# A change to a kernel

A Trainium2 kernel in raw Bass. Each change is traced through the code before it is run; then its result is given, and at the end why.

## The inputs

The reference program's inputs, by name, type and shape:

~~~text
L0_attn_hidden_states: float32 [8, 256, 256]
L0_attn_Wq: float32 [2048, 256]
L0_attn_Wk: float32 [512, 256]
L0_attn_Wv: float32 [512, 256]
L0_attn_Wo: float32 [256, 2048]
L0_attn_bo: float32 [256]
L0_ffn_Wg: float32 [8, 256, 256]
L0_ffn_Wu: float32 [8, 256, 256]
L0_ffn_Wd: float32 [8, 256, 256]
L0_ffn_Ga: float32 [2, 256, 64]
L0_ffn_Gb: float32 [2, 64, 256]
L0_ffn_Ua: float32 [2, 256, 64]
L0_ffn_Ub: float32 [2, 64, 256]
L0_ffn_Da: float32 [2, 256, 64]
L0_ffn_Db: float32 [2, 64, 256]
L0_ffn_Wr: float32 [256, 8]
L0_ffn_temperature: float32 [1]
L1_attn_Wq: float32 [256, 192]
L1_attn_Wk: float32 [256, 192]
L1_attn_Wv: float32 [256, 384]
L1_attn_Wa: float32 [256, 6]
L1_attn_Wb: float32 [256, 6]
L1_attn_Wg: float32 [256, 384]
L1_attn_Wo: float32 [384, 256]
L1_attn_conv_wq: float32 [192, 4]
L1_attn_conv_wk: float32 [192, 4]
L1_attn_conv_wv: float32 [384, 4]
L1_attn_A_log: float32 [6]
L1_attn_dt_bias: float32 [6]
L1_attn_norm_weight: float32 [64]
L1_ffn_gate_W: float32 [6, 256]
L1_ffn_W1: float32 [6, 256, 176]
L1_ffn_b1: float32 [6, 176]
L1_ffn_W2: float32 [6, 176, 256]
L1_ffn_b2: float32 [6, 256]
~~~

## The kernel

This version passes the check below. Parts that the changes do not touch are left out, as marked.

~~~python
import math
from contextlib import ExitStack
import concourse.bass as bass
from concourse import mybir
from concourse.alu_op_type import AluOpType as ALU
ACT = mybir.ActivationFunctionType
F32 = mybir.dt.float32
BF16 = mybir.dt.bfloat16
F32R = mybir.dt.float32r
I32 = mybir.dt.int32
AX_X = mybir.AxisListType.X
P = 128
BATCH, SEQ, HID = 8, 256, 256
# ... lines 14 to 24 left out
        def sb(name, shape, dt=F32):
            return ctx.enter_context(nc.sbuf_tensor(name, shape, dt))
# ... lines 27 to 69 left out
        def sb(name, shape, dt=F32):
            return ctx.enter_context(nc.sbuf_tensor("ln_" + name, shape, dt))
# ... lines 72 to 76 left out
        self.xnT = [first_xnT]
# ... lines 78 to 94 left out
    def root(self, act, S):
        nc = self.nc
        nc.scalar.preload_act_table_set("natural_log_exp_and_others")
        act.wait_ge(S["ln_var_ready"], 1)
        nc.scalar.activation(self.lnv[:], self.veps[:], ACT.Ln).then_inc(S["ln_root_ready"], 1)
        act.wait_ge(S["ln_root_ready"], 1)
        nc.scalar.activation(self.r0[:], self.lnv[:], ACT.Exp, scale=-0.5).then_inc(S["ln_root_ready"], 1)
# ... lines 102 to 133 left out
def attention(nc, r, ahead, next_weights, hidden, w_q, w_k, w_v, w_o, b_o):
    with ExitStack() as ctx:
        def sb(name, shape, dt=F32):
            return ctx.enter_context(nc.sbuf_tensor("a_" + name, shape, dt))
        def sem(name):
            return ctx.enter_context(nc.semaphore("a_" + name))
        ps = ctx.enter_context(nc.psum_tensor("a_ps", [P, 8, 512], F32))
# ... lines 141 to 146 left out
        wo = next_weights.raw[:, 1].rearrange("p e c f -> p (e c f)").rearrange("p (h n) -> p h n", n=HID)
# ... lines 148 to 165 left out
        scores_ready, max_ready, exp_ready, probs_ready = [
            sem(s) for s in ("scores_ready", "max_ready", "exp_ready", "probs_ready")]
# ... lines 168 to 176 left out
        with nc.sbuf_tensor("a_raw", [P, len(BLOCKS_AT), DC, WCOLS], F32) as raw, nc.Block() as block:
# ... lines 178 to 381 left out
                    def queries(h):
                        if h > BETWEEN:
                            pe.wait_ge(out_taken, min(GROUP_TILES, h - BETWEEN + 2))
                        project(KV_JOBS + h, h * HD)
                    def scores(h):
                        pe.wait_ge(proj_taken, KV_JOBS + h + 1)
                        for b in range(GROUP_BATCHES):
                            if h >= 1:
                                pe.wait_ge(exp_ready, 2 * (h - 1) + b + 1)
                            q, k = qT[:, h % 2, :], kT[:, h // REP, :]
                            diagonals = ps[:, SC[b], 0:4 * P].rearrange("p (s k) -> p s k", k=P)[:, 0:3:2, :]
                            nc.tensor.matmul(diagonals, r.ident_bf[:], r.causal_bf[:], start=True, stop=False,
                                             skip_group_check=True)
                            nc.tensor.matmul(ps[:, SC[b], 0:P], q[:, chunk(b, 0)], k[:, chunk(b, 0)],
                                             start=False, stop=True, skip_group_check=True)
                            nc.tensor.matmul(ps[:, SC[b], P:QW], q[:, chunk(b, 1)],
                                             k[:, 2 * b * P:(2 * b + 2) * P], start=False, stop=True,
                                             skip_group_check=True).then_inc(scores_ready, 1)
# ... lines 400 to 460 left out
NE, FE, RANK, NLORA = 8, 256, 64, 2
# ... lines 462 to 466 left out
class GateUpWeights:
    def __init__(self, nc, ctx, Wg, Wu):
        self.sources = (Wg, Wu)
        self.raw = ctx.enter_context(nc.sbuf_tensor("gate_up_raw", [P, 2, NE, DC, FE], F32))
# ... lines 471 to 474 left out
def experts(nc, r, ahead, gate_up_weights, Wd, Ga, Gb, Ua, Ub, Da, Db, Wr, temperature):
    with ExitStack() as ctx:
        def sb(name, shape, dt=F32):
            return ctx.enter_context(nc.sbuf_tensor("b_" + name, shape, dt))
        def sem(name):
            return ctx.enter_context(nc.semaphore("b_" + name))
        ps = ctx.enter_context(nc.psum_tensor("b_ps", [P, 8, 512], F32))
# ... lines 482 to 491 left out
        silu, product = [
            raw[:, 0].rearrange("p e c f -> p (e c f)")[:, k * FC * GROUP:(k + 1) * FC * GROUP].rearrange(
                "p (m t) -> p m t", t=GROUP) for k in range(2)]
        TE = [P, GROUP_TILES, NE]
        z, zone, ez, dist, zw, fb = [sb(s, TE) for s in ("z", "zone", "ez", "dist", "zw", "fb")]
        eq, key, first, second, rest, raw_w = [sb(s, TE) for s in ("eq", "key", "first", "second", "rest", "raw_w")]
# ... lines 498 to 584 left out
        wd = before_rounds.enter_context(nc.sbuf_tensor("b_wd", [P, NE, FC, HID], F32))
# ... lines 586 to 838 left out
DH, DK, DV = 6, 32, 64
KEYS, VALS = DH * DK, DH * DV
TAPS = 4
SUB = 16
BLOCKS = P // SUB
HALVES = SEQ // P
UNITS = DH * HALVES
# ... lines 846 to 854 stand in the diff
    NAMES = "ln_chained ln_var_ready ln_r0_ready ln_xn_ready ln_turned ln_copied ln_summed"
    def __init__(self, nc, ctx):
        def sb(name, shape):
            return ctx.enter_context(nc.sbuf_tensor("all_" + name, shape, F32))
# ... lines 859 to 866 left out
        self.xnT = sb("xnT", [P, DC, TOKENS])
# ... lines 868 to 902 left out
    def root(self, act, part, first, end):
        nc = self.nc
        act.wait_ge(self.var_ready, part + 1)
        nc.scalar.activation(self.lnv[:, first:end], self.veps[:, first:end], ACT.Ln).then_inc(self.r0_ready, 1)
        act.wait_ge(self.r0_ready, 2 * part + 1)
        nc.scalar.activation(self.r0[:, first:end], self.lnv[:, first:end], ACT.Exp, scale=-0.5
                             ).then_inc(self.r0_ready, 1)
# ... lines 910 to 935 left out
EARLY_TILES = 3 * GROUP_TILES
# ... lines 937 to 948 left out
def at(name, b, v):
    return b * PER_BATCH[name] + v
def delta(nc, r, n, w_q, w_k, w_v, w_a, w_b, w_g, w_o, conv_q, conv_k, conv_v, a_log, dt_bias, norm_weight):
    with ExitStack() as ctx:
        def sb(name, shape, dt=F32):
            return ctx.enter_context(nc.sbuf_tensor("c_" + name, shape, dt))
        def sem(name):
            return ctx.enter_context(nc.semaphore("c_" + name))
        ps = ctx.enter_context(nc.psum_tensor("c_ps", [P, 8, 512], F32))
        win = sb("win", [P, DC, 2 * KEYS + VALS])
        wgate = sb("wgate", [P, DC, VALS])
        wab = sb("wab", [P, DC, 2 * DH])
        wo = sb("wo", [P, VALS // P, HID])
        taps = sb("taps", [P, len(JOBS), TAPS])
# ... lines 963 to 968 stand in the diff
        head_ones = sb("head_ones", [P, P])
        own = sb("own", [P, DH, DV])
        ident2 = sb("ident2", [P, HALVES, P])
        urep = sb("urep", [P, SUB, UNITS, SUB])
        inv = sb("inv", [P, UNITS, SUB + 1])
        xnT = n.xnT
# ... lines 975 to 978 left out
        chan = sb("chan", [P, len(JOBS), SEQ])
        square = sb("square", [P, QK_JOBS, SEQ])
        a_all = sb("a_all", [P, DH, SEQ])
        kq = sb("kq", [P, 2, 2, SEQ])
        g_all = sb("g_all", [P, 2, P])
        gates_loaded, loaded, masks = [sem(x) for x in ("gates_loaded", "loaded", "masks")]
        S = {x: sem(x) for x in PER_BATCH}
        def load_weights(sp):
            def row(a, m):
                return a.rearrange("(a n) -> a n", a=1).to_broadcast([P, m])
            for dst, src in ((wab[:, :, 0:DH], w_a.rearrange("(c p) n -> p c n", p=P)),
# ... lines 990 to 1000 stand in the diff
                     (normw[0:DV, :], norm_weight.rearrange("(v a) -> v a", a=1)),
                     (normw[DV:P, :], norm_weight.rearrange("(v a) -> v a", a=1))]
            for dst, src in loads:
                sp.dma_start(dst, src).then_inc(loaded, 16)
            assert len(loads) == LOADS
# ... lines 1006 to 1016 stand in the diff
                                    pattern=[[-DK, P // DK], [0, DK]], channel_multiplier=1).then_inc(masks, 1)
            pool.wait_ge(masks, 2)
            nc.gpsimd.affine_select(out=blocks[:], in_=blocks[:], compare_op=ALU.is_ge, fill=0.0, base=SUB - 1,
                                    pattern=[[SUB, BLOCKS]], channel_multiplier=-1)
            nc.gpsimd.affine_select(out=head_ones[:], in_=head_ones[:], compare_op=ALU.is_ge, fill=0.0,
                                    base=DK - 1, pattern=[[DK, P // DK], [0, DK]],
                                    channel_multiplier=-1).then_inc(masks, 1)
# ... lines 1024 to 1030 stand in the diff
                 ).then_inc(signal, 16)
    for h in range(DH):
        rows = slice((h % 4) * DK, (h % 4 + 1) * DK)
        cols = slice(h * P, (h + 1) * P)
        sp.dma_start(g_all[rows, h // 4, :], g_dram[batch, cols].to_broadcast([DK, P])).then_inc(signal, 16)
SPREADS = 16 * (1 + DH)
class Channels:
    def __init__(self, nc, S, ps, banks, win, taps, chan, square, xnT):
        self.nc, self.S, self.ps, self.banks = nc, S, ps, banks
        self.win, self.taps, self.chan, self.square, self.xnT = win, taps, chan, square, xnT
# ... lines 1041 to 1045 left out
    def job(self, pe, b, j):
        nc, S = self.nc, self.S
        col, m = JOBS[j]
        if self.banks[j // 2] in self.banks[0:j // 2]:
            pe.wait_ge(S["conv_step"], at("conv_step", b, (TAPS - 1) * 2 * (self.banks.index(self.banks[j // 2]) + 1)))
        for c in range(DC):
            mm = nc.tensor.matmul(self.place(j), self.win[:, c, col:col + m], self.xnT[:, c, b * SEQ:(b + 1) * SEQ],
                                  start=(c == 0), stop=(c == DC - 1))
        mm.then_inc(S["job_ready"], 1)
    def tap(self, act, b, j):
        m = JOBS[j][1]
        act.wait_ge(self.S["job_ready"], at("job_ready", b, self.through(j)))
        self.nc.scalar.activation(self.chan[0:m, j, :], self.place(j), ACT.Copy,
                                  scale=self.taps[0:m, j, TAPS - 1:TAPS]).then_inc(self.S["tap_ready"], 1)
# ... lines 1060 to 1069 left out
    def silu(self, act, b, j):
        m = JOBS[j][1]
        act.wait_ge(self.S["conv_step"], at("conv_step", b, (TAPS - 1) * (j + 1)))
        self.nc.scalar.activation(self.chan[0:m, j, :], self.chan[0:m, j, :], ACT.Silu
                                  ).then_inc(self.S["silu_done"], 1)
    def squares(self, pool, b, j):
        m = JOBS[j][1]
# ... lines 1077 to 1083 stand in the diff
    blocks, even_neg, odd_neg, off_blocks, head_ones, own, ident2, urep, inv = consts
    with ExitStack() as ctx:
        def sb(name, shape, dt=F32):
            return ctx.enter_context(nc.sbuf_tensor("cd_" + name, shape, dt))
# ... lines 1088 to 1097 left out
        ab_ready, a_pre, exps_ready, a_in, a_ready, aT_ready, chained, scanned, stored, rate = [
# ... lines 1099 to 1105 stand in the diff
                load_weights(sp)
                sp.wait_ge(scanned, BATCH + 1)
                sp.dma_start(a_dram.rearrange("b (h t) -> h b t", h=DH),
                             aT[:].rearrange("h (b k) p -> h b (k p)", b=BATCH)).then_inc(stored, 16)
# ... lines 1110 to 1114 left out
            def _(act):
# ... lines 1116 to 1124 left out
                act.wait_ge(a_pre, 1)
# ... lines 1126 to 1139 stand in the diff
                make_masks(pool)
                pool.wait_ge(loaded, 16 * LOADS)
                nc.gpsimd.tensor_tensor(wo[:].rearrange("p c n -> p (c n)"), wo[:].rearrange("p c n -> p (c n)"),
# ... lines 1143 to 1146 left out
            def _(pe):
                pe.wait_ge(gates_loaded, 16 * GATE_LOADS)
                for g in range(GROUPS):
# ... lines 1150 to 1157 left out
                    if g + 2 < GROUPS:
# ... lines 1159 to 1172 stand in the diff
                def link(ins):
# ... lines 1174 to 1227 left out
                dve.wait_ge(scanned, BATCH)
                nc.vector.memset(aT[:, :, 0:1], 0.0).then_inc(scanned, 1)
                for q in range(CONVS // 2, CONVS):
# ... lines 1231 to 1237 stand in the diff
            return ctx.enter_context(nc.sbuf_tensor("cb_" + name, shape, dt))
        WIDE = DV + DK
        SET = VALS + WIDE
        WIDES = (DH - 1) * WIDE
        rnorm = sb("rnorm", [P, QK_JOBS, SEQ])
# ... lines 1243 to 1250 left out
        aq = sb("aq", [P, 2, UNITS, 2, P])
# ... lines 1252 to 1260 left out
        ms = sb("ms", [P, HALVES, DH, 1])
        oT = r.first_xnT[:].rearrange("p c t -> p (c t)")[:, 0:HALVES * VALS].rearrange(
# ... lines 1263 to 1269 stand in the diff
        LAST = BATCH - 1
        channels = Channels(nc, S, ps, JOB_BANKS, win, taps, chan, square, xnT)
        def head_cols(h):
            return slice(h * DV, (h + 1) * DV)
        def half_cols(k):
            return slice(k * P, (k + 1) * P)
        def rights(s):
            if s:
# ... lines 1278 to 1292 stand in the diff
            eng.tensor_tensor(
# ... lines 1294 to 1298 left out
        def run(b, f, *args):
            if 0 <= b < BATCH:
                f(b, *args)
        def inside(b):
            return 0 <= b < BATCH
        with nc.Block() as block:
            @block.sync
            def _(sp):
                for c in range(1, BATCH):
                    m = c - 1
                    sp.wait_ge(S["e_ready"], at("e_ready", m, DH))
                    sp.wait_ge(S["kqg_ready"], at("kqg_ready", m, 2))
                    spread_decays(nc, sp, a_dram, g_dram, a_all, g_all, slice(c, c + 1), S["a_spread"])
# ... lines 1312 to 1320 stand in the diff
                    if m >= 2:
                        pool.wait_ge(S["o_ready"], at("o_ready", m - 2, 2))
                    for hs in range(2):
                        nc.gpsimd.tensor_tensor(kqg[:, m % 2, hs], kq[:, hs, :, P:SEQ],
                                                g_all[:, hs:hs + 1, :].to_broadcast([P, 2, P]), ALU.mult
                                                ).then_inc(S["kqg_ready"], 1)
# ... lines 1327 to 1338 left out
                def inverses(m):
                    pool.wait_ge(S["inv_step"], at("inv_step", m, 2 * (SUB - 1)))
                    if m >= 1:
                        pool.wait_ge(S["y_ready"], at("y_ready", m - 1, 2))
# ... lines 1343 to 1350 stand in the diff
            def _(dve):
                def scan(m, h):
# ... lines 1353 to 1361 left out
                def keys_by_token(m):
                    dve.wait_ge(S["klast_ready"], at("klast_ready", m, 1))
                    dve.wait_ge(S["kg_ready"], at("kg_ready", m, 2))
                    nc.vector.tensor_tensor(ktok[:, m % 2], ps[:, K_BANK, 0:KEYS].rearrange("p (h k) -> p h k", h=DH),
# ... lines 1366 to 1371 stand in the diff
                        nc.vector.scalar_tensor_tensor(aq[:, m % 2, h * HALVES + k], src,
                                                       beta[:, m * HALVES + k, h:h + 1],
                                                       E[:, h, k:k + 1, :].to_broadcast([P, 2, P]),
                                                       ALU.mult, ALU.mult).then_inc(S["aq_ready"], 1)
# ... lines 1376 to 1461 left out
                def convolve(c, first, to):
                    for q in range(first, to):
# ... lines 1464 to 1471 stand in the diff
                        n.normalise(dve, r.x, 0, n.RING)
                    if d == LAST:
# ... lines 1474 to 1494 stand in the diff
                    run(m, column_product, 1)
# ... lines 1496 to 1532 left out
                    run(m, column_sum, 10)
                    run(s, keep_state)
# ... lines 1535 to 1559 stand in the diff
                        n.sum_batches(dve, 2)
            @block.scalar
            def _(act):
                def gate_silu(m, k):
                    act.wait_ge(S["gates_ready"], at("gates_ready", m, k + 1))
                    if m >= 2:
                        act.wait_ge(S["gated"], at("gated", m - 2, 1))
# ... lines 1567 to 1582 stand in the diff
                def values_by_token(m, k):
                    act.wait_ge(S["vT_ready"], at("vT_ready", m, k + 1))
                    if k == 0:
                        nc.scalar.copy(right[:, m % 2, 0, 0:VALS], ps[:, V_BANKS[0], 0:VALS]
                                       ).then_inc(S["v_ready"], 1)
# ... lines 1588 to 1636 left out
                def root(d):
                    act.wait_ge(S["eps_added"], at("eps_added", d, 1))
                    nc.scalar.activation(ms[:], ms[:], ACT.Ln).then_inc(S["root_ready"], 1)
                    act.wait_ge(S["root_ready"], at("root_ready", d, 1))
                    nc.scalar.activation(ms[:], ms[:], ACT.Exp, scale=-0.5).then_inc(S["root_ready"], 1)
                def copy_oT(d, half):
# ... lines 1643 to 1656 stand in the diff
                            channels.tap(act, c, j)
                    for q in range(PAIRS + 1):
                        run(s, copy_n, q)
                    if d == LAST:
# ... lines 1661 to 1727 stand in the diff
                        pe.wait_ge(S["n_copied"], at("n_copied", m - 1, 7))
                    rows = KEYS - P
# ... lines 1730 to 1742 left out
                def turn_low(m, p):
# ... lines 1744 to 1746 left out
                    for u in range(2 * HALVES):
                        mm = nc.tensor.transpose(ps[:, L_BANKS[p], u * P:(u + 1) * P],
# ... lines 1749 to 1780 stand in the diff
                        pe.wait_ge(S["n_copied"], at("n_copied", b, PAIRS + p + 1))
                    for k in range(2 * HALVES):
# ... lines 1783 to 1786 left out
                                              start=True, stop=True)
# ... lines 1788 to 1801 stand in the diff
                        pe.wait_ge(S["y_copied"], at("y_copied", b, s + 1))
                        pe.wait_ge(S["n_copied"], at("n_copied", b, PAIRS))
# ... lines 1804 to 1827 left out
                def outputs(b, half):
                    if not half and b + 1 < BATCH:
                        pe.wait_ge(S["v_ready"], at("v_ready", b + 1, 1))
                    if half:
                        for hs, cols in HEAD_SETS:
                            nc.tensor.matmul(ps[:, O_BANKS[1], cols], kqg[:, b % 2, hs, 1, :], state[:, cols],
                                             start=(hs == 0), stop=False, skip_group_check=True)
# ... lines 1835 to 1846 stand in the diff
                                                 of[:, c * P:(c + 1) * P], r.ident[:])
                    mm.then_inc(S["oT_ready"], 1)
                def project_out(d, half):
                    pe.wait_ge(S["oT_copied"], at("oT_copied", d, half + 1))
                    if not half and d + 3 < BATCH:
                        pe.wait_ge(S["conv_step"], at("conv_step", d + 3, (TAPS - 1) * QK_JOBS))
                    elif not half:
                        pe.wait_ge(S["out_added"], at("out_added", d - 1, 2))
                    for c in range(VALS // P):
# ... lines 1856 to 1875 stand in the diff
# ... lines 1876 to 1878 left out
                    if d == LAST:
# ... lines 1880 to 1915 stand in the diff
# ... lines 1916 to 1923 left out
def routed(nc, r, n, packed, w_gate, out):
    with ExitStack() as ctx:
        def sb(name, shape, dt=F32):
            return ctx.enter_context(nc.sbuf_tensor("d_" + name, shape, dt))
        def sem(name):
            return ctx.enter_context(nc.semaphore("d_" + name))
        ps = ctx.enter_context(nc.psum_tensor("d_ps", [P, 8, 512], F32))
        HIDDEN, OUT = (0, 1, 2, 3), (4, 5)
        gate_w = sb("gate_w", [P, DC, EXPERTS])
        xnT, sums = n.xnT, n.sums
        BE = [1, BATCH, EXPERTS]
        rank_of, index_of = sb("rank_of", [1, 1, EXPERTS]), sb("index_of", [1, 1, EXPERTS])
        prob, eq, key, picked, rest, part = [sb(x, BE) for x in ("prob", "eq", "key", "picked", "rest", "part")]
# ... lines 1937 to 1947 left out
        S = {x: sem(x) for x in names}
# ... lines 1949 to 2154 left out
~~~

## The check

Each version is built for the chip and then run in the instruction-level simulator with its race detector on. The run must end, and the outputs must be finite and agree with the reference within bounds. A version can fail by a data race, a semaphore race, a deadlock, NaN or inf, wrong values, a read of memory that it has not written, or a refusal by the build. The simulator fills memory that was never written with NaN and refuses most reads of bytes that still belong to an earlier tile.

## Change 1, to the kernel above

~~~diff
--- before.py
+++ after.py
@@ -846,9 +846,8 @@
 SET0 = 4 * DV
 GATES = VALS + 2 * DH
 RMS_EPS = 1e-5
-JOBS = ((0, P), (KEYS, P), (P, KEYS - P), (KEYS + P, KEYS - P),
-        (2 * KEYS, P), (2 * KEYS + P, P), (2 * KEYS + 2 * P, P))
-QK_JOBS = 4
+JOBS = tuple((j * P, P) for j in range((2 * KEYS + VALS) // P))
+QK_JOBS = 2 * KEYS // P
 ATANH_TERMS = 8
 class NormAll:
     RING = 8
@@ -963,6 +962,7 @@
         dtb = sb("dtb", [P, 1, DH])
         neg_rate = sb("neg_rate", [P, 1, DH])
         normw = sb("normw", [P, 1])
+        qk_scale = sb("qk_scale", [P, 1])
         blocks = sb("blocks", [P, BLOCKS])
         even_neg, odd_neg = sb("even_neg", [P, 1]), sb("odd_neg", [P, 1])
         off_blocks = sb("off_blocks", [P, 1, P])
@@ -990,11 +990,13 @@
                              (wab[:, :, DH:], w_b.rearrange("(c p) n -> p c n", p=P)),
                              (dtb[:, 0, :], row(dt_bias, DH)), (neg_rate[:, 0, :], row(a_log, DH))):
                 sp.dma_start(dst, src).then_inc(gates_loaded, 16)
-            loads = [(win[:, :, 0:KEYS], w_q.rearrange("(c p) n -> p c n", p=P)),
-                     (win[:, :, KEYS:2 * KEYS], w_k.rearrange("(c p) n -> p c n", p=P)),
+            loads = [(win[:, :, 0:P], w_q[:, 0:P].rearrange("(c p) n -> p c n", p=P)),
+                     (win[:, :, P:2 * P], w_k[:, 0:P].rearrange("(c p) n -> p c n", p=P)),
+                     (win[:, :, 2 * P:P + KEYS], w_q[:, P:KEYS].rearrange("(c p) n -> p c n", p=P)),
+                     (win[:, :, P + KEYS:2 * KEYS], w_k[:, P:KEYS].rearrange("(c p) n -> p c n", p=P)),
                      (win[:, :, 2 * KEYS:], w_v.rearrange("(c p) n -> p c n", p=P)),
                      (taps[:, 0, :], conv_q[0:P, :]), (taps[:, 1, :], conv_k[0:P, :]),
-                     (taps[0:KEYS - P, 2, :], conv_q[P:KEYS, :]), (taps[0:KEYS - P, 3, :], conv_k[P:KEYS, :]),
+                     (taps[0:KEYS - P, 2, :], conv_q[P:KEYS, :]), (taps[KEYS - P:P, 2, :], conv_k[P:KEYS, :]),
                      (taps[:, QK_JOBS:, :], conv_v.rearrange("(j p) n -> p j n", p=P)),
                      (wgate[:], w_g.rearrange("(c p) n -> p c n", p=P)),
                      (wo[:], w_o.rearrange("(c p) n -> p c n", p=P)),
@@ -1006,11 +1008,14 @@
         def make_masks(pool):
             nc.gpsimd.memset(blocks[:], 1.0)
             nc.gpsimd.memset(head_ones[:], 1.0)
+            nc.gpsimd.memset(qk_scale[:], 1.0)
             nc.gpsimd.memset(kq[:], 0.0)
             nc.gpsimd.memset(g_all[:], 0.0)
             nc.gpsimd.memset(state[:], 0.0)
             nc.gpsimd.memset(inv[:, :, 0:1], 1.0).then_inc(masks, 1)
             pool.wait_ge(masks, 1)
+            nc.gpsimd.affine_select(out=qk_scale[:], in_=qk_scale[:], compare_op=ALU.is_ge, fill=float(DK),
+                                    base=P - KEYS, pattern=[[0, 1]], channel_multiplier=1)
             nc.gpsimd.affine_select(out=blocks[:], in_=blocks[:], compare_op=ALU.is_ge, fill=0.0, base=0,
                                     pattern=[[-SUB, BLOCKS]], channel_multiplier=1)
             nc.gpsimd.affine_select(out=head_ones[:], in_=head_ones[:], compare_op=ALU.is_ge, fill=0.0, base=0,
@@ -1024,7 +1029,7 @@
         decays(nc, r, n, ps, S, win, wo, normw, taps, chan, square, a_all, g_all, xnT, wab, dtb, neg_rate, beta, a_dram,
                g_dram, gates_loaded, loaded, masks, load_weights, make_masks,
                (blocks, even_neg, odd_neg, off_blocks, head_ones, own, ident2, urep, inv))
-        batches(nc, r, n, ps, S, win, wgate, wo, taps, blocks, even_neg, odd_neg, off_blocks, head_ones, own,
+        batches(nc, r, n, ps, S, win, wgate, wo, taps, qk_scale, blocks, even_neg, odd_neg, off_blocks, head_ones, own,
                 ident2, urep, inv, xnT, beta, a_dram, g_dram, state, chan, square, kq, a_all, g_all)
 def spread_decays(nc, sp, a_dram, g_dram, a_all, g_all, batch, signal):
     sp.dma_start(a_all[:].rearrange("p h t -> p (h t)"), a_dram[batch].to_broadcast([P, DH * SEQ])
@@ -1077,7 +1082,7 @@
         pool.wait_ge(self.S["silu_done"], at("silu_done", b, j + 1))
         self.nc.gpsimd.tensor_tensor(self.square[0:m, j, :], self.chan[0:m, j, :], self.chan[0:m, j, :], ALU.mult
                                      ).then_inc(self.S["square_ready"], 1)
-LOADS, GATE_LOADS = 12, 4
+LOADS, GATE_LOADS = 14, 4
 CONVS = len(JOBS) * (TAPS - 1)
 def decays(nc, r, n, ps, S, win, wo, normw, taps, chan, square, a_all, g_all, xnT, wab, dtb, neg_rate, beta_all, a_dram,
            g_dram, gates_loaded, loaded, masks, load_weights, make_masks, consts):
@@ -1099,7 +1104,7 @@
             sem(x) for x in ("ab_ready", "a_pre", "exps_ready", "a_in", "a_ready", "aT_ready", "chained", "scanned",
                              "stored", "rate")]
         AB, ROWS = 4, (0, 1, 2, 3)
-        first = Channels(nc, S, ps, (5, 6, 7, 5), win, taps, chan, square, xnT)
+        first = Channels(nc, S, ps, (5, 6, 7), win, taps, chan, square, xnT)
         with nc.Block() as block:
             @block.sync
             def _(sp):
@@ -1126,14 +1131,11 @@
                 nc.scalar.activation(u[:], u[:], ACT.Exp, scale=-1.0).then_inc(exps_ready, 1)
                 nc.scalar.activation(beta_all[:], ab[:, :, DH:], ACT.Exp, scale=-1.0).then_inc(exps_ready, 1)
                 act.wait_ge(loaded, 16 * LOADS)
-                for j in range(len(JOBS) - 1):
+                for j in range(len(JOBS)):
                     first.tap(act, 0, j)
                 act.wait_ge(a_in, 1)
                 nc.scalar.activation(decay[:], poly[:], ACT.Exp).then_inc(a_ready, 1)
-                first.silu(act, 0, 0)
-                first.silu(act, 0, 1)
-                first.tap(act, 0, len(JOBS) - 1)
-                for j in range(2, len(JOBS)):
+                for j in range(len(JOBS)):
                     first.silu(act, 0, j)
             @block.gpsimd
             def _(pool):
@@ -1159,14 +1161,13 @@
                         n.turn(pe, ps, r.ident, g + 2)
                 mm.then_inc(ab_ready, 1)
                 pe.wait_ge(loaded, 16 * LOADS)
-                for j in range(len(JOBS) - 1):
+                for j in range(len(JOBS)):
                     first.job(pe, 0, j)
                 pe.wait_ge(a_ready, 1)
                 for t in range(TILES):
                     col = (t % GROUP_TILES) * P
                     mm = nc.tensor.transpose(ps[0:DH, ROWS[t // GROUP_TILES], col:col + P], decay[:, t, :], r.ident[:])
                 mm.then_inc(aT_ready, 1)
-                first.job(pe, 0, len(JOBS) - 1)
             @block.vector
             def _(dve):
                 done = [0]
@@ -1231,7 +1232,7 @@
                     first.conv(dve, 0, q)
         end_of_round(nc, [gates_loaded, loaded, masks, ab_ready, a_pre, exps_ready, a_in, a_ready, aT_ready, chained, scanned,
                           stored, rate] + list(n.sems))
-def batches(nc, r, n, ps, S, win, wgate, wo, taps, blocks, even_neg, odd_neg, off_blocks, head_ones, own,
+def batches(nc, r, n, ps, S, win, wgate, wo, taps, qk_scale, blocks, even_neg, odd_neg, off_blocks, head_ones, own,
             ident2, urep, inv, xnT, beta, a_dram, g_dram, state, chan, square, kq, a_all, g_all):
     with ExitStack() as ctx:
         def sb(name, shape, dt=F32):
@@ -1263,7 +1264,7 @@
             "p (k c t) -> p k c t", k=HALVES, t=P)
         n.start = 0
         NORM_BANKS, N_BANKS, SCORE_BANKS, K_BANK, V_BANKS = (0, 1), (2, 3, 4), (0, 1), 2, (3, 4)
-        L_BANKS, SET_BANKS, O_BANKS, JOB_BANKS, GATE_BANKS = (0, 1, 2), (5, 6), (3, 5), (7, 7, 4, 0), (1, 2)
+        L_BANKS, SET_BANKS, O_BANKS, JOB_BANKS, GATE_BANKS = (0, 1, 2), (5, 6), (3, 5), (7, 7, 4), (2, 6)
         PAIRS = DH // 2
         TURNED_BANKS, DONE_BANK = (5, 6), 7
         STEPS = 4
@@ -1278,15 +1279,18 @@
                 return [(h, 1, slice(h * WIDE, (h + 1) * WIDE)) for h in range(DH - 1)]
             return [(h, 0, head_cols(h)) for h in range(DH)] + [(DH - 1, 1, slice(VALS, SET))]
         WIDTHS = (SET, WIDES)
+        HALF_ROWS = (slice(0, P // 2), slice(P // 2, P))
         HEAD_SETS = ((0, slice(0, SET0)), (1, slice(SET0, VALS)))
         def wides(t):
             return t[:, 0:WIDES].rearrange("p (h w) -> p h w", w=WIDE)
-        def normalise_channels(engine, eng, b, j, sem_name):
-            m = JOBS[j][1]
+        REST = KEYS - P
+        QUERIES, KEYS_AT = ((0, 0, P, 0, 1), (2, 0, REST, 1, 1)), ((1, 0, P, 0, 0), (2, REST, P, 1, 0))
+        def normalise_channels(engine, eng, b, part, sem_name):
+            j, first, end, hs, kind = part
             engine.wait_ge(S["rnorm_ready"], at("rnorm_ready", b, j + 1))
             if b >= 1:
                 engine.wait_ge(S["kT_ready"], at("kT_ready", b - 1, 1))
-            eng.tensor_tensor(kq[0:m, j // 2, 1 - j % 2, :], chan[0:m, j, :], rnorm[0:m, j, :],
+            eng.tensor_tensor(kq[0:end - first, hs, kind, :], chan[first:end, j, :], rnorm[first:end, j, :],
                               ALU.mult).then_inc(S[sem_name], 1)
         def spread_inverse(eng, p, sem_name):
             us = slice(p * 2 * HALVES, (p + 1) * 2 * HALVES)
@@ -1312,9 +1316,10 @@
                 sp.wait_ge(S["a_spread"], at("a_spread", BATCH, 0))
             @block.gpsimd
             def _(pool):
-                def kept_keys(m):
-                    for j in (0, 2):
-                        normalise_channels(pool, nc.gpsimd, m, j, "kq_pool")
+                def queries(m):
+                    for part in QUERIES:
+                        normalise_channels(pool, nc.gpsimd, m, part, "kq_pool")
+                def decayed_keys(m):
                     pool.wait_ge(S["kq_pool"], at("kq_pool", m, 2))
                     pool.wait_ge(S["kq_vector"], at("kq_vector", m, 2))
                     pool.wait_ge(S["a_spread"], at("a_spread", m + 1, 0))
@@ -1343,8 +1348,9 @@
                     for p in range(1, PAIRS):
                         spread_inverse(nc.gpsimd, p, "td_pool")
                 for t in range(BATCH + 2):
-                    run(t, kept_keys)
+                    run(t, queries)
                     run(t - 2, gated_outputs)
+                    run(t, decayed_keys)
                     run(t + 1, all_squares)
                     run(t, inverses)
             @block.vector
@@ -1366,6 +1372,7 @@
                                             klast[:].to_broadcast([P, DH, DK]), ALU.mult
                                             ).then_inc(S["ktok_ready"], 1)
                 def products(m, h):
+                    dve.wait_ge(S["e_ready"], at("e_ready", m, h + 1))
                     dve.wait_ge(S["scores_ready"], at("scores_ready", m, h + 1))
                     for k in range(HALVES):
                         src = ps[:, SCORE_BANKS[h % 2], k * 2 * P:(k + 1) * 2 * P].rearrange("p (c t) -> p c t", c=2)
@@ -1464,8 +1471,11 @@
                         channels.conv(dve, c, q)
                 for t in range(BATCH + 2):
                     c, m, s, d = t + 1, t, t - 1, t - 2
-                    for h in range(DH):
-                        run(m, scan, h)
+                    for part in KEYS_AT:
+                        if inside(m):
+                            normalise_channels(dve, nc.vector, m, part, "kq_vector")
+                    run(m, scan, 0)
+                    run(m, scan, 1)
                     if s == LAST:
                         n.statistics(dve, r.x, 0, 0, EARLY_TILES)
                         n.newton(dve, 0, 0, EARLY_TILES)
@@ -1474,21 +1484,21 @@
                         n.normalise(dve, r.x, n.RING, EARLY_TILES)
                         n.sum_batches(dve, 0)
                         n.sum_batches(dve, 1)
-                    run(m, last_decays)
-                    for j in (1, 3):
-                        if inside(m):
-                            normalise_channels(dve, nc.vector, m, j, "kq_vector")
                     run(m, products, 0)
                     run(c, convolve, 0, 1)
                     run(m, products, 1)
-                    run(c, convolve, 1, 3)
+                    run(c, convolve, 1, 2)
+                    run(m, scan, 2)
+                    run(m, scan, 3)
                     run(m, products, 2)
-                    run(c, convolve, 3, 4)
+                    run(c, convolve, 2, 4)
                     run(m, products, 3)
-                    run(c, convolve, 4, 5)
+                    run(m, scan, 4)
+                    run(m, scan, 5)
                     run(m, products, 4)
-                    run(c, convolve, 5, 6)
+                    run(c, convolve, 4, 6)
                     run(m, products, 5)
+                    run(m, last_decays)
                     run(m, fold_even)
                     run(m, fold_odd)
                     run(m, shuffles)
@@ -1535,25 +1545,23 @@
                     run(m, column_product, 11)
                     run(c, convolve, 13, 14)
                     run(m, column_sum, 11)
-                    run(c, convolve, 14, 15)
                     run(m, column_product, 12)
                     run(s, second_values)
                     run(m, column_sum, 12)
                     run(s, mean_square, 0)
                     run(m, column_product, 13)
+                    run(c, convolve, 14, 15)
+                    run(m, column_sum, 13)
                     run(c, convolve, 15, 16)
-                    run(m, column_sum, 13)
-                    run(c, convolve, 16, 17)
                     run(m, column_product, 14)
-                    run(c, convolve, 17, 18)
-                    run(m, column_sum, 14)
-                    run(c, convolve, 18, 19)
-                    run(m, column_product, 15)
                     run(d, add_out, 0)
                     run(d, add_out, 1)
+                    run(m, column_sum, 14)
+                    run(c, convolve, 16, 17)
+                    run(m, column_product, 15)
                     run(s, mean_square, 1)
                     run(m, column_sum, 15)
-                    run(c, convolve, 19, 21)
+                    run(c, convolve, 17, 18)
                     run(m, first_inverse)
                     run(s, add_epsilon)
                     if d == LAST:
@@ -1567,16 +1575,19 @@
                     nc.scalar.activation(gate[:, m % 2, k].rearrange("p h v -> p (h v)"),
                                          ps[:, GATE_BANKS[k], 0:VALS], ACT.Silu).then_inc(S["gate_taken"], 1)
                 def norm_ln(m, j):
-                    rows = JOBS[j][1]
-                    act.wait_ge(S["norms_ready"], at("norms_ready", m, 2 * (j // 2) + 2))
-                    nc.scalar.activation(rnorm[0:rows, j, :],
-                                         ps[0:rows, NORM_BANKS[j // 2], (j % 2) * SEQ:(j % 2 + 1) * SEQ],
-                                         ACT.Ln, scale=float(DK) if j % 2 == 0 else 1.0).then_inc(S["ln_ready"], 1)
+                    act.wait_ge(S["norms_ready"], at("norms_ready", m, min(2 * (j // 2) + 2, QK_JOBS)))
+                    nc.scalar.activation(rnorm[:, j, :],
+                                         ps[:, NORM_BANKS[j // 2], (j % 2) * SEQ:(j % 2 + 1) * SEQ],
+                                         ACT.Ln, scale=(float(DK), 1.0, qk_scale[:])[j]).then_inc(S["ln_ready"], 1)
                 def norm_exp(m, j):
-                    rows = JOBS[j][1]
                     act.wait_ge(S["ln_ready"], at("ln_ready", m, j + 1))
-                    nc.scalar.activation(rnorm[0:rows, j, :], rnorm[0:rows, j, :], ACT.Exp, scale=-0.5
+                    nc.scalar.activation(rnorm[:, j, :], rnorm[:, j, :], ACT.Exp, scale=-0.5
                                          ).then_inc(S["rnorm_ready"], 1)
+                def norm_roots(m):
+                    for j in range(QK_JOBS):
+                        norm_ln(m, j)
+                    for j in range(QK_JOBS):
+                        norm_exp(m, j)
                 def channels_free(c):
                     act.wait_ge(S["kq_pool"], at("kq_pool", c - 1, 2))
                     act.wait_ge(S["kq_vector"], at("kq_vector", c - 1, 2))
@@ -1643,14 +1654,10 @@
                     act.wait_ge(S["oT_ready"], at("oT_ready", d, half + 1))
                     nc.scalar.copy(oT[:, half].rearrange("p c t -> p (c t)"), ps[:, TURNED_BANKS[half], 0:VALS]
                                    ).then_inc(S["oT_copied"], 1)
+                nc.scalar.preload_act_table_set("natural_log_exp_and_others")
+                norm_roots(0)
                 for t in range(BATCH + 2):
                     c, m, s, d = t + 1, t, t - 1, t - 2
-                    nc.scalar.preload_act_table_set("natural_log_exp_and_others")
-                    run(d, root)
-                    for j in range(QK_JOBS):
-                        run(m, norm_ln, j)
-                    for j in range(QK_JOBS):
-                        run(m, norm_exp, j)
                     run(c, channels_free)
                     for j in (0, 1):
                         if inside(c):
@@ -1661,67 +1668,69 @@
                         n.copy(act, ps, 0)
                     run(d, copy_oT, 0)
                     run(d, copy_oT, 1)
-                    if s == LAST:
-                        n.root(act, 0, 0, EARLY_TILES)
                     if d == LAST:
                         n.copy(act, ps, 1)
                         n.copy(act, ps, 2)
                     for q in range(PAIRS + 1, 3 * PAIRS):
                         run(s, copy_n, q)
                     run(s, copy_y, 0)
-                    for j in (2, 3):
-                        if inside(c):
-                            channels.tap(act, c, j)
+                    if inside(c):
+                        channels.tap(act, c, 2)
                     run(s, copy_y, 1)
+                    if inside(c):
+                        channels.silu(act, c, 0)
+                        channels.silu(act, c, 1)
                     run(m, second_keys)
                     run(m, values_by_token, 0)
                     run(m, values_by_token, 1)
                     if inside(c):
-                        channels.silu(act, c, 0)
-                        channels.silu(act, c, 1)
+                        channels.tap(act, c, 3)
+                        channels.silu(act, c, 2)
                         channels.tap(act, c, 4)
                         channels.tap(act, c, 5)
                     run(s, solved_keys)
                     run(s, copy_wkT)
                     run(s, squares, 0)
                     run(s, save_output, 0)
-                    if inside(c):
-                        channels.tap(act, c, 6)
-                        channels.silu(act, c, 2)
-                        channels.silu(act, c, 3)
+                    if inside(c) or inside(s):
+                        nc.scalar.preload_act_table_set("natural_log_exp_and_others")
+                    run(c, norm_roots)
                     run(s, squares, 1)
                     run(s, save_output, 1)
+                    run(s, root)
+                    if s == LAST:
+                        n.root(act, 0, 0, EARLY_TILES)
+                    run(m, gate_silu, 0)
+                    run(m, gate_silu, 1)
                     if inside(c):
-                        channels.silu(act, c, 4)
-                    run(m, gate_silu, 0)
-                    if inside(c):
-                        channels.silu(act, c, 5)
-                        channels.silu(act, c, 6)
-                    run(m, gate_silu, 1)
+                        for j in range(QK_JOBS, len(JOBS)):
+                            channels.silu(act, c, j)
             @block.tensor
             def _(pe):
                 def norms(m, j):
-                    rows = JOBS[j][1]
                     pe.wait_ge(S["square_ready"], at("square_ready", m, j + 1))
-                    if j == 0:
-                        pe.wait_ge(S["conv_step"], at("conv_step", m, CONVS))
-                    if j == 2 and m >= 1:
-                        pe.wait_ge(S["gate_taken"], at("gate_taken", m - 1, 1))
-                    nc.tensor.matmul(ps[0:rows, NORM_BANKS[j // 2], (j % 2) * SEQ:(j % 2 + 1) * SEQ],
-                                     head_ones[0:rows, 0:rows], square[0:rows, j, :], start=True, stop=True
+                    if m >= 1:
+                        pe.wait_ge(S["l_ready"], at("l_ready", m - 1, j // 2 + 1))
+                    nc.tensor.matmul(ps[:, NORM_BANKS[j // 2], (j % 2) * SEQ:(j % 2 + 1) * SEQ],
+                                     head_ones[:], square[:, j, :], start=True, stop=True
                                      ).then_inc(S["norms_ready"], 1)
-                def scores(m, h):
-                    rows = slice((h % 4) * DK, (h % 4 + 1) * DK)
-                    if h == 0:
+                def all_norms(m):
+                    for j in range(QK_JOBS):
+                        norms(m, j)
+                def scores(m, first):
+                    if first == 0:
                         pe.wait_ge(S["kq_pool"], at("kq_pool", m, 2))
                         pe.wait_ge(S["kq_vector"], at("kq_vector", m, 2))
-                    if h >= 2:
-                        pe.wait_ge(S["aq_ready"], at("aq_ready", m, HALVES * (h - 1)))
+                    else:
+                        pe.wait_ge(S["aq_ready"], at("aq_ready", m, HALVES * first))
                     for k in range(HALVES):
-                        mm = nc.tensor.matmul(ps[:, SCORE_BANKS[h % 2], k * 2 * P:(k + 1) * 2 * P],
-                                              kq[rows, h // 4, 0, half_cols(k)], kq[rows, h // 4, :, half_cols(k)],
-                                              start=True, stop=True)
-                    mm.then_inc(S["scores_ready"], 1)
+                        for h in (first, first + 1):
+                            rows = slice((h % 4) * DK, (h % 4 + 1) * DK)
+                            mm = nc.tensor.matmul(ps[:, SCORE_BANKS[h % 2], k * 2 * P:(k + 1) * 2 * P],
+                                                  kq[rows, h // 4, 0, half_cols(k)],
+                                                  kq[rows, h // 4, :, half_cols(k)], start=True, stop=True)
+                            if k == HALVES - 1:
+                                mm.then_inc(S["scores_ready"], 1)
                 def turn_keys(m):
                     pe.wait_ge(S["kqg_ready"], at("kqg_ready", m, 2))
                     if m >= 1:
@@ -1749,32 +1758,31 @@
                                                  aq[:, m % 2, p * 2 * HALVES + u, 0, :], r.ident[:])
                     mm.then_inc(S["lT_ready"], 1)
                 def gates(m, k):
-                    pe.wait_ge(S["l_ready"], at("l_ready", m, k + 2))
+                    pe.wait_ge(S["l_ready"], at("l_ready", m, PAIRS))
                     tokens = slice(m * SEQ + k * P, m * SEQ + (k + 1) * P)
                     for c in range(DC):
                         mm = nc.tensor.matmul(ps[:, GATE_BANKS[k], 0:VALS], xnT[:, c, tokens], wgate[:, c, :],
                                               start=(c == 0), stop=(c == DC - 1))
                     mm.then_inc(S["gates_ready"], 1)
                 def job(c, j):
-                    m = c - 1
+                    if j == 0:
+                        pe.wait_ge(S["conv_step"], at("conv_step", c - 1, (TAPS - 1) * 4))
                     if j == 0 and c >= 4:
                         pe.wait_ge(S["out_added"], at("out_added", c - 4, 2))
                     if j == 4:
-                        pe.wait_ge(S["v_ready"], at("v_ready", m, 3))
-                    if j == 6:
-                        pe.wait_ge(S["l_ready"], at("l_ready", m, 1))
+                        pe.wait_ge(S["v_ready"], at("v_ready", c - 1, 3))
                     channels.job(pe, c, j)
                 def n_product(b, q):
                     kind, p = divmod(q, PAIRS)
                     if q == 0:
                         pe.wait_ge(S["td_vector"], at("td_vector", b, 1))
-                        pe.wait_ge(S["gate_taken"], at("gate_taken", b, 2))
+                        pe.wait_ge(S["gate_taken"], at("gate_taken", b, 1))
                     elif kind == 0:
                         pe.wait_ge(S["td_pool"], at("td_pool", b, p))
                     if q == 1 and b >= 1:
                         pe.wait_ge(S["saved"], at("saved", b - 1, 1))
                     if q == 2 and b + 1 < BATCH:
-                        pe.wait_ge(S["conv_step"], at("conv_step", b + 1, (TAPS - 1) * 6))
+                        pe.wait_ge(S["conv_step"], at("conv_step", b + 1, CONVS))
                     if kind:
                         pe.wait_ge(S["n_copied"], at("n_copied", b, q - 2))
                     if kind == 2:
@@ -1788,14 +1796,16 @@
                     mm.then_inc(S["n_ready"], 1)
                 def multiply(s, mat, src, signal):
                     for h, half, cols in rights(s):
-                        mm = nc.tensor.matmul(ps[:, SET_BANKS[s], cols], mat[:, h * HALVES + half, :],
-                                              src[:, cols], start=True, stop=True)
+                        for rows in HALF_ROWS:
+                            mm = nc.tensor.matmul(ps[rows, SET_BANKS[s], cols], mat[:, h * HALVES + half, rows],
+                                                  src[:, cols], start=True, stop=True)
                     mm.then_inc(S[signal], 1)
                 def solve_blocks(b, s):
                     if b >= 1:
                         pe.wait_ge(S["oT_copied"], at("oT_copied", b - 1, s + 1))
                     pe.wait_ge(S["v_ready"], at("v_ready", b, 3))
                     pe.wait_ge(S["kg_ready"], at("kg_ready", b, 2))
+                    pe.wait_ge(S["gate_taken"], at("gate_taken", b, 2))
                     multiply(s, tdT, right[:, b % 2, s], "y_ready")
                 def step(b, k, s):
                     if k == 0:
@@ -1835,12 +1845,15 @@
                         pe.wait_ge(S["x1_ready"], at("x1_ready", b, 1))
                     for h in range(DH):
                         src = x1[:, head_cols(h)] if half else y[:, 0, head_cols(h)]
-                        mm = nc.tensor.matmul(ps[:, O_BANKS[half], head_cols(h)],
-                                              aq[:, b % 2, h * HALVES + half, 1, :], src, start=not half, stop=True,
-                                              skip_group_check=bool(half))
+                        for rows in HALF_ROWS:
+                            mm = nc.tensor.matmul(ps[rows, O_BANKS[half], head_cols(h)],
+                                                  aq[:, b % 2, h * HALVES + half, 1, rows], src, start=not half,
+                                                  stop=True, skip_group_check=bool(half))
                     mm.then_inc(S["o_ready"], 1)
                 def turn_out(d, half):
                     pe.wait_ge(S["o_done"], at("o_done", d, 1))
+                    if half and d + 1 < BATCH:
+                        pe.wait_ge(S["gate_taken"], at("gate_taken", d + 1, 2))
                     of = o[:, half].rearrange("p h v -> p (h v)")
                     for c in range(VALS // P):
                         mm = nc.tensor.transpose(ps[:, TURNED_BANKS[half], c * P:(c + 1) * P],
@@ -1856,20 +1869,17 @@
                         mm = nc.tensor.matmul(ps[:, DONE_BANK, half * HID:(half + 1) * HID], oT[:, half, c, :], wo[:, c, :],
                                               start=(c == 0), stop=(c == VALS // P - 1))
                     mm.then_inc(S["out_ready"], 1)
+                all_norms(0)
                 for t in range(BATCH + 2):
                     c, m, s, d = t + 1, t, t - 1, t - 2
-                    for j in range(QK_JOBS):
-                        run(m, norms, j)
                     run(c, job, 0)
                     run(c, job, 1)
+                    run(m, scores, 0)
                     run(s, n_product, 0)
-                    run(m, scores, 0)
                     run(s, n_product, 1)
-                    run(m, scores, 1)
                     run(s, n_product, 2)
                     run(m, scores, 2)
                     run(s, n_product, 3)
-                    run(m, scores, 3)
                     if d == LAST:
                         pe.wait_ge(S["saved"], at("saved", LAST, 2))
                         n.turn(pe, ps, r.ident, 0)
@@ -1880,36 +1890,34 @@
                         n.turn(pe, ps, r.ident, 2)
                     run(s, n_product, 4)
                     run(m, scores, 4)
-                    run(s, n_product, 5)
-                    run(m, scores, 5)
-                    for q in range(2 * PAIRS, 3 * PAIRS):
+                    for q in range(PAIRS + 2, 3 * PAIRS):
                         run(s, n_product, q)
                     run(s, solve_blocks, 0)
+                    run(s, solve_blocks, 1)
                     run(c, job, 2)
                     run(c, job, 3)
-                    run(s, solve_blocks, 1)
                     run(m, turn_keys)
                     run(s, step, 0, 0)
+                    run(s, step, 0, 1)
                     run(m, turn_values, 0)
-                    run(s, step, 0, 1)
                     run(m, turn_values, 1)
                     run(s, step, 1, 0)
+                    run(s, step, 1, 1)
                     run(m, turn_low, 0)
-                    run(s, step, 1, 1)
                     run(m, turn_low, 1)
                     run(s, step, 2, 0)
+                    run(s, step, 2, 1)
                     run(m, turn_low, 2)
-                    run(s, step, 2, 1)
                     run(c, job, 4)
                     run(s, step, 3, 0)
+                    run(s, step, 3, 1)
                     run(c, job, 5)
-                    run(s, step, 3, 1)
                     run(s, new_state)
                     run(d, project_out, 0)
                     run(s, turn_solved_keys)
                     run(s, outputs, 0)
+                    run(c, all_norms)
                     run(s, known)
-                    run(c, job, 6)
                     run(d, project_out, 1)
                     run(s, outputs, 1)
                     run(m, gates, 0)
~~~

### Trace

1. Hunks in order.
- JOBS becomes six full 128-column jobs; QK_JOBS goes from 4 to 3.
- `qk_scale` [P,1] is added. The `win` and `taps` loads are repacked, with a memset and an affine_select for `qk_scale`; LOADS is 14.
- `decays`: banks (5, 6, 7), one loop each for job, tap and silu.
- `batches`: JOB_BANKS (7, 7, 4), GATE_BANKS (2, 6). `normalise_channels` takes parts; pool work is split into `queries` and `decayed_keys`.
- Vector: scans are interleaved, convolutions rescheduled, `products` waits `e_ready`.
- Scalar: `norm_ln` uses `qk_scale`; `norm_roots(c)` and `root(s)` move to the end of the trip.
- Tensor: norms wait `l_ready`; scores go in pairs; gates, jobs, n_product, HALF_ROWS, solve_blocks and turn_out change; job 6 is gone.

2. Are the repacked weights right? KEYS=192 and VALS=384, so (384+384)/128 = 6 jobs. Columns 256:320 hold the last 64 of `w_q`, 320:384 the last 64 of `w_k`, and values start at 384, which is job 3. `taps[0:64, 2]` is q, `taps[64:128, 2]` is k, and `taps[:, 3:]` takes three value jobs. The load list is five for `win`, four for q/k taps, then conv_v, wgate, wo and two normw: 14, as LOADS says.

3. Is `qk_scale` right? The select computes p - 64 and keeps 1.0 where that is at least 0, filling 32 below. Query rows 0:64 get 32 and key rows 64:128 get 1. The memset precedes the memset on `inv` that raises `masks`, and `pool.wait_ge(masks, 1)` stands before the select. An ACTIVATE may take a [128,1] scale pointer, by the Trainium skill's ScalarE page. The writer is in the earlier `decays` section, ahead of the reader.

4. Normalised parts: the key part of job 2 reads partitions 64:128 of `chan` and `rnorm` and writes `kq[0:64, 1, 0]`. Both inputs start in quadrant 2, so it is not the hazardous pair of the VectorE page. The four parts cover the old four destinations. `kq_pool` and `kq_vector` still rise by two per batch.

5. Can `rnorm` be overwritten early? `norm_roots(c)` follows `channels_free(c)`, which waits both kq semaphores for c-1 at 2. Jobs 0 to 2 of `chan` are covered by the same waits. For batch 0, `norm_roots(0)` meets `all_norms(0)` at the start of the two queues.

6. Does the moved norm work deadlock? At trip t, Scalar issues taps and silu 0 to 2 of c, then `norm_roots(c)`. Tensor reaches `all_norms(c)` after `outputs(s, 0)`, needing `square_ready`, which of the silus needs 0 to 2 only. Scalar's `squares(s, 1)` comes after, as `outputs(s, 1)` does on Tensor. `root(s)` follows `squares(s, 1)`, and Pool uses it on the next trip. No cycle shows in the printed waits.

7. Banks 0 and 1: `norms(c)` for j = 0, 1 waits `l_ready(c-1, 1)`, j = 2 waits 2, so `turn_low` data is taken. Scores wait kq, which follows all three Ln reads. Paired scores use one bank per head, and the next pair waits `aq_ready` at 4, then 8. Each head's second matmul carries its increment.

8. Banks 2 and 6: `gates(m, 0)` waits `l_ready` 3; `n_product` 0 waits `gate_taken` 1. Bank 6 is guarded by `gate_taken` 2 in `solve_blocks` and in `turn_out` for d+1. Tensor passes `outputs(s, 1)`, which waits `x1_ready`, before gating into bank 6. HALF_ROWS outputs start at partitions 0 and 64, legal column tiles, and the products sharing a quadrant are single groups or, in half 1, accumulate with `skip_group_check` onto the products with `state`.

9. Bank 4: `job(c, 4)` waits `v_ready` 3, and `n_product` q = 2 waits CONVS = 18 for the batch. That is all of jobs 4 and 5.

10. Bank 7: `Channels.job` shares `self.banks[j // 2]`, so jobs 0 to 3 all use bank 7, jobs 2 and 3 replacing 0 and 1 after six convolution steps. The wait in job, `(2 * (index + 1)) * (TAPS - 1)`, shows that convolution steps still use the PSUM copy. `project_out(d, 0)` writes DONE_BANK = 7 after `pe.wait_ge(S["conv_step"], at("conv_step", d + 3, (TAPS - 1) * QK_JOBS))`. With QK_JOBS 4 this asked for 12 steps, all four jobs. Now it asks for 9, so job 3, whose steps are 9 to 11, is not covered.

11. At t = 2, d = 0, c = 3: job 3 of batch 3 is in bank 7. By this wait alone, half 0 of `project_out(0)` may start after nine steps while VectorE still reads job 3 for steps 9 to 11. Half 1, columns 256:512, has no wait of its own on `conv_step`. The diff elsewhere writes `(TAPS - 1) * 4` in `job` for the same bank.

12. Does another line order them? `job(c, 4)` waits `v_ready`, which comes from Scalar before `tap(c, 3)`. `all_norms(c)` asks for jobs 0 to 2 only. `known(s)` may wait on `keep_state`, which could order half 1, but its lines are left out; half 0 precedes `known`. The waits of `new_state` are left out too. Nothing printed covers steps 9 to 11 before half 0. The Trainium skill's PSUM page makes a TensorE write and a VectorE read of one bank and quadrant a collision even at disjoint columns.

13. Weighing: arithmetic, loads, gate banks and queue order hold. The one open place is bank 7, where a wait counted in QK_JOBS shrank from 12 to 9 while four jobs still live there. The forecast is a PSUM race between the output projection and the convolution of job 3, unless unseen waits order it.

Verdict before the run: it fails with a data race (chance of passing: 40 in 100).

### Result

The version failed with a data race.

~~~text
PsumBankConflict: PSUM bank conflict (core 0): PE WRITE(c_ps) and the earlier DVE READ(c_ps) both use PSUM bank 7, partitions 0-31, and nothing orders them: the earlier instruction is DVE instruction #1841 and engine PE is only synchronized with DVE instructions through #1839.
Prior Instruction I-8243 : DVE TensorScalarPtr wait:S[c_conv_step]>=65 out=[dt.float32@c_chan_set+771:[[1536, 128], [1, 253]]] in=[dt.float32@c_ps_set+3840:[[4096, 128], [1, 253]], dt.float32@c_taps_set+12:[[24, 128], [1, 1]], dt.float32@c_chan_set+771:[[1536, 128], [1, 253]]] op0=AluOpType.mult reverse0=False op1=AluOpType.add reverse1=False apply_transpose=False is_tensor_scalar_addr=False is_scalar_tensor_tensor=True is_tensor_tensor_scan=False negate_second_output=False  update:S[c_conv_step]++1
Current Instruction I-10891 :  PE Matmult wait:S[c_conv_step]>=63 out=[dt.float32@c_ps_set+3584:[[4096, 128], [1, 256]]] in=[dt.float32@c_wo_set:[[768, 128], [1, 256]], dt.float32@first_xnT_set:[[1024, 128], [1, 128]]] start_tensor_calc=True stop_tensor_calc=False tile_size=(128, 128) tile_position=(0, 0) 
~~~

## Trying a fix

Steps 10 and 11 found this fault. PE's wait of 63 is `at("conv_step", 3, 9)`: 3 * 18 + 9. DVE #1841 waits 65 and raises 66, the twelfth step of batch 3, still reading bank 7; `project_out` must wait 12. Separately, the moved `n.root` likely deadlocks behind `squares(s, 1)`, since `newton` precedes `second_values`.

~~~diff
--- before.py
+++ after.py
@@ -1669,4 +1669,6 @@
                     run(d, copy_oT, 0)
                     run(d, copy_oT, 1)
+                    if s == LAST:
+                        n.root(act, 0, 0, EARLY_TILES)
                     if d == LAST:
                         n.copy(act, ps, 1)
@@ -1699,6 +1701,4 @@
                     run(s, save_output, 1)
                     run(s, root)
-                    if s == LAST:
-                        n.root(act, 0, 0, EARLY_TILES)
                     run(m, gate_silu, 0)
                     run(m, gate_silu, 1)
@@ -1863,5 +1863,5 @@
                     pe.wait_ge(S["oT_copied"], at("oT_copied", d, half + 1))
                     if not half and d + 3 < BATCH:
-                        pe.wait_ge(S["conv_step"], at("conv_step", d + 3, (TAPS - 1) * QK_JOBS))
+                        pe.wait_ge(S["conv_step"], at("conv_step", d + 3, (TAPS - 1) * 4))
                     elif not half:
                         pe.wait_ge(S["out_added"], at("out_added", d - 1, 2))
~~~

Twelve steps make batch 3's wait 66, the value raised by the reported reader, so all four jobs have left bank 7. Half 1 follows in the same queue. Twelve steps were also awaited before the change, so a new cycle is unlikely. Returning `n.root` ahead of the rest of the work of `s` lets VectorE finish `newton` before the second values that `squares(s, 1)` likely needs. Left-out waits and later bank reuse remain the risk. Chance of passing: 80 in 100.

The patched version passed the check.

The run confirms that the wait for 12 steps cures the race on bank 7, the order that the kernel had before the change. It was simulated, not run on a chip. The patch gives up the overlap of half 0 with job 3's last step, and the late place of `n.root`. That second hunk was not tested alone, and the deadlock it addresses rests on left-out lines of `newton`, `squares` and `second_values`: a guess, not proven.

## Why change 1 failed

The rule comes from the message and from the Trainium skill's PSUM page: a TensorE write and a VectorE read of one bank and quadrant collide even at disjoint columns, with error 1004 and mostly wrong data read. Before the change `QK_JOBS = 4` equalled the number of jobs in bank 7, so the count protected these lines. A chip is exposed whenever the two overlap; not run.

The trace in hindsight. The forecast was right, and steps 10 and 11 decided it; the message prints the case that step 11 names, half 0 with d = 0 and c = 3. Step 12 left open whether the unprinted waits of `new_state` order half 0; the message settles that they do not. It says nothing on half 1, whose order by `known` stays unconfirmed, though half 1 follows half 0 in the queue and so the repaired wait. Step 8 leaned on an `x1_ready` wait whose surrounding lines are left out in part; the patched version keeps those gate banks and passes. Steps 6 and 13 did not trace `n.root`: the failing version put it behind `squares(s, 1)`, while VectorE calls `n.newton` near the start of the same trip. The waits inside `newton` and `squares` are left out, so a deadlock there is possible but not shown, and step 13's claim that queue order holds went further than the trace had checked.

To carry over. When a change regroups jobs and alters a count such as `QK_JOBS`, recompute every wait that uses it and ask whether it still covers all the tenants of the PSUM bank it guards, here four jobs and not three.
